# A change to a kernel

A Trainium2 kernel in raw Bass. Each change is traced through the code before it is run; then its result is given, and at the end why.

## The inputs

From the reference program:

~~~python
kernel_name = 'mk_gnn_preln_d2_gnn_r8_3df9b3'
~~~

The reference program's inputs, by name, type and shape:

~~~text
x: float32 [6250, 128]
src: int32 [106250]
dst: int32 [106250]
edge_attr_128: float32 [106250, 128]
L0_gnn_W_l1: float32 [128, 128]
L0_gnn_b_l1: float32 [128]
L0_gnn_W_r1: float32 [128, 128]
L0_gnn_W_l2: float32 [128, 128]
L0_gnn_b_l2: float32 [128]
L0_gnn_W_r2: float32 [128, 128]
L0_gnn_W_l3: float32 [128, 128]
L0_gnn_b_l3: float32 [128]
L0_gnn_W_r3: float32 [128, 128]
L1_gnn_mw1: float32 [256, 128]
L1_gnn_mb1: float32 [128]
L1_gnn_uw1: float32 [256, 128]
L1_gnn_ub1: float32 [128]
L1_gnn_uw2: float32 [128, 128]
L1_gnn_ub2: float32 [128]
~~~

## The kernel

This version passes the check below. Parts that the changes do not touch are left out, as marked.

~~~python
from contextlib import ExitStack
import concourse.bass as bass
from concourse import mybir
F32 = mybir.dt.float32
BF16 = mybir.dt.bfloat16
F16 = mybir.dt.float16
I32 = mybir.dt.int32
U32 = mybir.dt.uint32
ALU = mybir.AluOpType
ACT = mybir.ActivationFunctionType
AX_X = mybir.AxisListType.X
P = 128
N = 6250
D = 128
E = 106250
EPS = 1e-5
NTILE = -(-N // P)
NP = NTILE * P
JC = 4
CH = JC * P
NCH = -(-NTILE // JC)
JL = NTILE - (NCH - 1) * JC
BT = 3
W = 31
NT = -(-E // (P * BT)) * BT
NB = NT // BT
EP = NT * P
PAD_DST = 8191
# ... lines 29 to 36 stand in the diff
NHALF = -(-NT // HALF)
CW = 10
GT = 12
G = 100
RG = 5
NR = 9
R0 = 7
NG = NR * RG
NC = NG * GT
SPLIT = R0 * RG * GT
KW = NTILE * CW
KEYS = KW + NTILE
KS = KEYS + KEYS % 2
LB = 6
NPAIR = 4
NBANK = 3
FAR = 1.0e6
PIECE = [10, 10, 10, 10, 9]
NPIECE = len(PIECE)
RING = 2
DB = 4
# ... lines 58 to 83 left out
def ticks(l):
    n = 0
    for i in range(TICKS[l]):
        n0 = n
        while n < BLOCKS[l] and block_tick(l, n) <= i:
            n += 1
# ... lines 90 to 95 stand in the diff
def after(eng, sem, value):
    if value > 0:
        eng.wait_ge(sem, value)
def staggered(*stages):
    for at in range(NCH + max(lag for lag, _ in stages)):
        for lag, stage in stages:
# ... lines 102 to 108 stand in the diff
        def sem(name):
            return ctx.enter_context(nc.semaphore(name))
        bank = [ctx.enter_context(nc.psum_tensor(f"bank{b}", [P, 512], F32)) for b in range(8)]
        table = [nc.dram_tensor(f"table{l}", [NP, D], F32).ap() for l in range(4)]
        counts = nc.dram_tensor("counts", [NG, P, NTILE * G], F16).ap()
        ident = sb("ident", [P, P])
# ... lines 115 to 118 left out
        wl = sb("wl", [P, 3, D])
        wr = sb("wr", [P, 3, D])
        mw = sb("mw", [P, 2, D])
        uw = sb("uw", [P, 2, D])
        uw2_sb = sb("uw2_sb", [P, D])
        bcol = sb("bcol", [P, 4])
# ... lines 125 to 130 stand in the diff
        left = sb("left", [P, NT])
        key = sb("key", [P, NC])
        low = sb("low", [P, NC], F16)
        group_rel = sb("group_rel", [P, R0 * RG, GT], F16)
        place_row = sb("place_row", [P, NC], I32)
        width = sb("width", [P, NG])
        left_n = sb("left_n", [P, 1])
# ... lines 138 to 144 stand in the diff
            "p (k t w h) -> p k t w h", k=HOTS, t=BT, h=2)
        PIECES, PAIRS, LOWS, DEGS = RING * RG * PIECE[0] * G, NPAIR * KS, 2 * LB * P, DB * RG * G
        region = sb("region", [P, PIECES + PAIRS + LOWS + DEGS], BF16)
        ring = region[:, 0:PIECES].bitcast(F16).rearrange("p (q b n) -> p q b n", q=RING, b=RG)
# ... lines 149 to 151 left out
        EF, PRE = NEF * HALF * P, NPRE * BT * D
        efT = region[:, 0:2 * EF].bitcast(F32).rearrange("p (q n) -> p q n", q=NEF)
        pre = region[:, 2 * EF:2 * EF + 2 * PRE].bitcast(F32).rearrange("p (q n) -> p q n", q=NPRE)
        msg = region[:, 2 * EF + 2 * PRE:2 * EF + 4 * PRE].bitcast(F32).rearrange("p (q t d) -> p q t d", q=NPRE, t=BT)
# ... lines 156 to 159 left out
        start_f, own, carry, offset, valid, outside, real = (
            a.bitcast(F32) for a in (start_i, own_i, carry_i, offset_i, valid_i, outside_i, real_i))
        rest_rows = gath[:, 0:2 * JC, :].rearrange("p (q j) d -> p q j d", q=2)
        dense_sum = sb("dense_sum", [P, RG * G])
        SHARED = 2 * NTILE * G
        shared = sb("shared", [P, SHARED], F16)
        stage = shared[:, :].rearrange("p (g h w) -> p g h w", g=2, h=NTILE)
# ... lines 167 to 172 stand in the diff
        rstd = sb("rstd", [P, 2, JC])
        shift = sb("shift", [P, 2, JC])
        idx_left = sb("idx_left", [P, 1], I32)
        gath_left, ef_left, pre_left, msg_left = (xin[:, 0, j, :] for j in range(4))
        hot_left = z[:, 0, :]
        consts_in = sem("consts_in")
        passed = sem("passed")
        edges_in = sem("edges_in")
        const_built = sem("const_built")
        prep = sem("prep")
        PREP_PLACES, PREP_LEFT = 8, 40
        prep_act = sem("prep_act")
        left_sum = sem("left_sum")
        flag_ready = sem("flag_ready")
        gathered = [sem(f"gathered{s}") for s in range(LAPS)]
        onehot_ready = sem("onehot_ready")
        block_summed = sem("block_summed")
        added = sem("added")
        lowhot_ready = sem("lowhot_ready")
        pairhot_ready = sem("pairhot_ready")
        starts_ready = sem("starts_ready")
        starts_step = sem("starts_step")
        tile_counted = sem("tile_counted")
        counts_ready = sem("counts_ready")
        counts_out = [sem(f"counts_out{k}") for k in range(2)]
        counts_in = [sem(f"counts_in{q}") for q in range(RING)]
        piece_used = sem("piece_used")
        degree_hot_ready = sem("degree_hot_ready")
        degree_hot_used = sem("degree_hot_used")
        round_drained = sem("round_drained")
        dense_added = sem("dense_added")
        ef_in = [sem(f"ef_in{q}") for q in range(NEF)]
# ... lines 205 to 215 stand in the diff
        PARTS = ["part0_ready", "part1_ready", "rest_ready", "parts_ready"]
        USED = [LN + PARTS, CONV + PARTS, CONV + PARTS, LN + ["agg_ready", "z_mm", "z_ready", "x1_ready", "hn_turned", "row_mm", "rows_ready", "h_added", "ub2_added"],
                ["z_mm", "z_ready", "row_mm", "rows_ready"]]
        USED[1] = USED[1] + ["sums_done", "degree_ready", "inverse_ready"]
        st = [{n: sem(f"n{k}_{n}") for n in names} for k, names in enumerate(USED)]
        LEFT = ["idx", "gathered", "onehot", "summed", "added"]
        lf = [{n: sem(f"left{l}_{n}") for n in LEFT + (["ef_in", "edge_mm", "pre", "msg"] if l == 3 else [])} for l in range(4)]
# ... lines 223 to 226 left out
        def node_rows(t, c, n):
            return t[cols(c, n), :].rearrange("(j p) d -> p j d", p=P)
        def by_tile(b, n):
            return bank[b][:, 0:n * P].rearrange("p (j d) -> p j d", j=n)
        def kept(c, n):
            return acc[:, 1, cols(c, n)].rearrange("p (j d) -> p j d", j=n)
# ... lines 233 to 238 left out
        def count_bank(t):
            return bank[2 + t % NBANK][:, 0:KW].rearrange("p (h w) -> p h w", h=NTILE)
        def sum_bank(ordinal):
            return bank[6 - ordinal % 2][:, 0:RG * G]
# ... lines 243 to 249 stand in the diff
        block = ctx.enter_context(nc.Block())
        @block.sync
# ... lines 252 to 258 stand in the diff
            sp.dma_start(first_i, tile_first.to_broadcast([P, NT])).then_inc(edges_in, 16)
            sp.dma_start(first_row[:, :], dst_first).then_inc(edges_in, 16)
            sp.dma_start(src_sb[:, :], src_t).then_inc(edges_in, 16)
            for c in range(EARLY, NCH):
                load_x_chunk(c)
            for to, of in [(wl[:, :, :], WlT), (wr[:, :, :], WrT), (mw[:, :, :], mw1.rearrange("(t k) m -> k t m", t=2)),
# ... lines 265 to 267 left out
                sp.dma_start(to, of).then_inc(consts_in, 16)
            for k in range(4):
                b = ub1 if k == 3 else bl[k]
                sp.dma_start(bcol[:, k:k + 1], b.rearrange("(d o) -> d o", o=1)).then_inc(consts_in, 16)
            def write_table(l, s, ready, of):
                def stage(c, q, n):
                    sp.wait_ge(s[ready], c + 1)
                    sp.dma_start(node_rows(table[l], c, n), of(c, q, n)).then_inc(table_in[l][q], 16)
                return stage
            staggered((0, write_table(0, st[0], "hn_ready", kept_rows)))
            def load_piece(l, r, p):
                at, w = sum(PIECE[:p]), PIECE[p]
# ... lines 280 to 284 left out
            def load_edges(h):
                w = min(HALF, NT - h * HALF) * P
                after(sp, edge_mm, 2 * (h - NEF + 1))
                sp.dma_start(efT[:, h % NEF, 0:w], edge_T[:, bass.ds(h * HALF * P, w)]).then_inc(ef_in[h % NEF], 16)
            for l in range(4):
                if l < 3:
                    for r in range(ROUNDS[l]):
                        for p in range(NPIECE):
                            if l == 0 and p == 0:
                                groups = RG * (r + 1)
                                for k in range(2):
                                    sp.wait_ge(counts_out[k], 16 * ((groups + 1 - k) // 2))
                            if not (l > 0 and r == 0 and p < RING):
                                load_piece(l, r, p)
                    if l == 0:
# ... lines 300 to 307 stand in the diff
                    s = lf[l]
                    with sp.Fori(0, NT) as t:
                        sp.wait_ge(s["added"], NCH * t + 1)
                        apart(sp)
                        sp.dma_start(idx_left[:, :], src_t[:, bass.ds(t, 1)],
                                     allow_slow_non_contiguous=True).then_inc(s["idx"], 16)
                        if l == 3:
                            sp.dma_start(ef_left, edge_T[:, bass.ds(t * P, P)]).then_inc(s["ef_in"], 16)
                    sp.wait_ge(s["added"], NCH * NT + 1)
# ... lines 317 to 319 left out
                elif l == 2:
                    sp.wait_ge(piece_used, NPIECE * ROUNDS_BEFORE[3])
# ... lines 322 to 325 left out
                elif l == 2:
                    def load_x(c, q, n):
                        after(sp, st[3]["x1_ready"], c - 1)
                        sp.dma_start(xin[:, q, 0:n], node_rows(x, c, n)).then_inc(x_in[q], 16)
                    staggered((9, write_table(3, st[3], "rows_ready", rows_rows)), (0, load_x))
            def write_out(c, q, n):
                sp.wait_ge(st[4]["rows_ready"], c + 1)
                sp.dma_start(node_rows(out, c, n), rows[:, q, 0:n]).then_inc(out_written[q], 16)
            staggered((0, write_out))
            sp.wait_ge(out_written[0], 16 * -(-NCH // 2))
            sp.wait_ge(out_written[1], 16 * (NCH // 2))
        @block.gpsimd
        def _(pool):
            nc.gpsimd.memset(ident[:, :], 0.0).then_inc(const_built, 1)
            nc.gpsimd.memset(ones[:, :], 1.0).then_inc(const_built, 1)
# ... lines 341 to 347 stand in the diff
                def stage(c, q, n):
                    pool.wait_ge(s["part0_ready"], c + 1)
                    after(pool, s["parts_ready"], c - 1)
                    after(pool, s["part1_ready"], c - 1)
                    nc.gpsimd.tensor_tensor(to[:, q, 0:n], of(c, q, n), parts[:, 0, c * JC:c * JC + n, :], ALU.subtract).then_inc(s["rest_ready"], 1)
                return stage
            def third_part(s, of):
                def stage(c, q, n):
                    pool.wait_ge(s["part1_ready"], c + 1)
                    nc.gpsimd.tensor_tensor(parts[:, 2, c * JC:c * JC + n, :], of[:, q, 0:n], parts[:, 1, c * JC:c * JC + n, :],
                                            ALU.subtract).then_inc(s["parts_ready"], 1)
# ... lines 359 to 367 left out
                nc.gpsimd.tensor_tensor(kept(c, n), kept(c, n), hn[:, q, 0:n], ALU.add).then_inc(st[3]["h_added"], 1)
# ... lines 369 to 377 left out
            nc.gpsimd.memset(shared[:, :].bitcast(F32), 0.0).then_inc(starts_ready, 1)
            nc.gpsimd.memset(acc[:, 0, :], 0.0).then_inc(acc_zeroed, NCH)
            for l in range(4):
                if l == 0:
                    staggered((1, third_part(st[0], rest_rows)), (0, first_rest(st[0], kept_rows, rest_rows)))
                    pool.wait_ge(st[0]["parts_ready"], NCH)
                    pool.wait_ge(st[0]["turned"], NCH)
                    for q in range(2):
                        pool.wait_ge(table_in[0][q], 16 * -(-(NCH - q) // 2))
                    nc.gpsimd.memset(acc[:, 1, :], 0.0).then_inc(degree_zeroed, 1)
                elif l == 3:
                    staggered((5, add_ub2), (4, add_h), (0, zero(st[3])))
                elif l == 1:
                    staggered((11, third_part(st[1], hn)), (9, first_rest(st[1], rows_rows, hn)), (8, zero(st[1])), (0, at_least_one))
                else:
                    staggered((3, third_part(st[l], hn)), (0, zero(st[l])))
# ... lines 394 to 402 stand in the diff
                    for j in range(BT):
                        t = BT * (FIRST[l] + n) + j
                        pool.indirect_dma_start(
                            out=gath[:, BT * place + j, :], out_offset=None, in_=table[l],
                            in_offset=bass.IndirectOffsetOnAxis(ap=src_sb[:, t:t + 1].bitcast(U32), axis=0),
                        ).then_inc(gathered[place], 16)
                pool.wait_ge(flag_ready, 1)
                n_left = pool.value_load(left_flag[0:1, 0:1], min_val=0, max_val=EP)
                with pool.If(n_left > 0):
                    s = lf[l]
                    with pool.Fori(0, NT) as t:
                        pool.wait_ge(s["idx"], 16 * t + 16)
                        apart(pool)
                        pool.indirect_dma_start(
                            out=gath_left, out_offset=None, in_=table[l],
                            in_offset=bass.IndirectOffsetOnAxis(ap=idx_left[:, 0:1].bitcast(U32), axis=0),
# ... lines 419 to 425 stand in the diff
                    act.wait_ge(s["var_ready"], c + 1)
                    nc.scalar.activation(std[:, q, 0:n], meanvar[:, q, 0:n, 1], ACT.Sqrt, bias=eps_col[:, 0:1]).then_inc(s["std_ready"], 1)
                return stage
            def positive(c, q, n):
                act.wait_ge(st[0]["y_ready"], c + 1)
# ... lines 431 to 433 left out
                m.then_inc(st[0]["hn_ready"], 1)
            def features(s, turned, b):
                def stage(c, q, n):
                    act.wait_ge(s[turned], c + 1)
                    nc.scalar.copy(hT[:, cols(c, n)], bank[b + q][:, 0:n * P]).then_inc(s["hT_ready"], 1)
                return stage
            def second_part(s, of):
                def stage(c, q, n):
                    act.wait_ge(s["rest_ready"], c + 1)
                    nc.scalar.copy(parts[:, 1, c * JC:c * JC + n, :], of[:, q, 0:n]).then_inc(s["part1_ready"], 1)
                return stage
            def first_part(c, q, n):
                act.wait_ge(st[0]["hn_ready"], c + 1)
                nc.scalar.copy(parts[:, 0, c * JC:c * JC + n, :], kept(c, n)).then_inc(st[0]["part0_ready"], 1)
# ... lines 448 to 450 left out
            for l in range(4):
                if l == 0:
                    act.wait_ge(prep, PREP_PLACES)
                    act.wait_ge(starts_ready, 1)
                    for t in range(NC):
                        g = t // GT
                        at = act.value_load(place_row[0:1, t:t + 1], min_val=0, max_val=G - CW)
# ... lines 458 to 460 left out
                        after(act, counts_ready, t)
                        nc.scalar.copy(stage[:, g % 2, :, bass.ds(at, CW)], count_bank(t)).then_inc(counts_ready, 1)
                        if t % GT == GT - 1:
# ... lines 464 to 473 stand in the diff
                    n_left = act.value_load(left_flag[0:1, 0:1], min_val=0, max_val=EP)
                    with act.If(n_left > 0):
                        s = lf[3]
                        with act.Fori(0, NT) as t:
                            act.wait_ge(s["pre"], t + 1)
                            nc.scalar.activation(msg_left, pre_left, ACT.Silu).then_inc(s["msg"], 1)
                elif l < 2:
                    s = st[l + 1]
                    def convolved(c, q, n):
# ... lines 483 to 486 left out
                        nc.scalar.activation(to, bank[q][:, 0:n * P], ACT.Relu, bias=bcol[:, l:l + 1]).then_inc(s["z_ready"], 1)
# ... lines 488 to 492 left out
                        nc.scalar.copy(parts[:, 0, c * JC:c * JC + n, :], by_tile(2 + q, n)).then_inc(s["part0_ready"], 1)
                    staggered((4, second_part(s, hn)), (2, by_rows), (0, convolved))
                else:
                    s = st[3]
                    def convolved(c, q, n):
                        act.wait_ge(s["z_mm"], c + 1)
                        after(act, s["turned"], c - 1)
                        nc.scalar.activation(z[:, q, 0:n * P], bank[q][:, 0:n * P], ACT.Identity, bias=bcol[:, 2:3]).then_inc(s["z_ready"], 1)
# ... lines 501 to 507 left out
                    staggered((7, features(s, "hn_turned", 4)), (5, normalised), (4, deviation(s)), (0, convolved))
            s = st[4]
            def updated(c, q, n):
                act.wait_ge(s["z_mm"], c + 1)
                after(act, s["row_mm"], c - 1)
                nc.scalar.activation(z[:, q, 0:n * P], bank[q][:, 0:n * P], ACT.Silu, bias=bcol[:, 3:4]).then_inc(s["z_ready"], 1)
# ... lines 514 to 520 stand in the diff
                    after(pe, s["hT_ready"], c - 1)
                    for j in range(n):
                        m = nc.tensor.transpose(bank[b + q][:, j * P:(j + 1) * P], of(c, q, n)[:, j, :], ident[:, :])
                    m.then_inc(s[turned], 1)
                return stage
            staggered((0, turn_rows(st[0], kept_rows, "turned", 2)))
            pe.wait_ge(st[0]["hT_ready"], NCH)
            pe.wait_ge(prep, PREP_LEFT)
            nc.tensor.matmul(bank[7][:, 0:1], ones[:, :], left_n[:, :], start=True, stop=True).then_inc(left_sum, 1)
            pe.wait_ge(consts_in, 16 * 11)
            pe.wait_ge(flag_ready, 1)
            def sum_block(l, n, rows_of):
                done = BLOCKS_BEFORE[l] + n
                place, fills = slot(l, n)
# ... lines 535 to 538 left out
                for j in range(BT):
                    t = BT * place + j
                    mm = nc.tensor.matmul(summed_in(l, n)[:, 0:W], rows_of(t, j), onehot[:, n % HOTS, j, :], start=(j == 0), stop=(j == BT - 1))
                if l == 0:
                    for j in range(BT):
                        mm = nc.tensor.matmul(summed_in(l, n)[:, W:2 * W], ones_h[:, :], onehot_h[:, n % HOTS, j, :, 1], start=(j == 0), stop=(j == BT - 1))
# ... lines 545 to 547 left out
            def count_tile(t):
# ... lines 549 to 552 left out
                mm = nc.tensor.matmul(count_bank(t), low_of(t), pairhot[:, t % NPAIR, 0:KW].rearrange("p (h w) -> p h w", h=NTILE),
                                      start=True, stop=(t == 0))
                if t > 0:
                    mm = nc.tensor.matmul(count_bank(t)[:, :, 0:1], low_of(t - 1),
                                          pairhot[:, (t - 1) % NPAIR, KW:KEYS].rearrange("p (h o) -> p h o", o=1), start=False, stop=True)
                mm.then_inc(tile_counted, 1)
            def dense_step(l, d):
# ... lines 560 to 568 left out
                if hi % JC == 0 and r == 0:
                    pe.wait_ge(st[l]["parts_ready"], hi // JC + 1)
                for a in range(3):
                    mm = nc.tensor.matmul(sum_bank(ordinal).rearrange("p (b n) -> p b n", b=RG), parts[:, a, hi, :],
                                          ring[:, q, :, h * G:(h + 1) * G],
                                          start=(hi == 0 and a == 0), stop=(hi == NTILE - 1 and a == 2))
                if h == PIECE[p] - 1:
                    mm.then_inc(piece_used, 1)
                if l == 0 and hi in DEGREE_AT:
# ... lines 578 to 581 left out
                    for j in range(DB):
                        mm = nc.tensor.matmul(bank[7][:, 0:RG * G], ones_h[:, :], degree_hot[:, j].rearrange("p b n -> p (b n)"),
                                              start=(b == 0 and j == 0), stop=(b == len(DEGREE_AT) - 1 and j == DB - 1))
                    mm.then_inc(degree_hot_used, 1)
            def edge_products(n):
# ... lines 587 to 598 stand in the diff
                        count_tile(i)
                    for n in blocks:
                        sum_block(l, n, lambda t, j: gath[:, t, :])
                    for d in steps:
                        dense_step(l, d)
                if l == 3:
                    pe.wait_ge(st[3]["rows_ready"], NCH)
                    for n in range(AHEAD):
                        edge_products(n)
# ... lines 608 to 613 stand in the diff
                with pe.If(n_left > 0):
                    s = lf[l]
                    with pe.Fori(0, NT) as t:
                        if l == 3:
                            pe.wait_ge(s["ef_in"], 16 * t + 16)
                            nc.tensor.matmul(bank[5][:, 0:D], ef_left, mw[:, 1, :], start=True, stop=True).then_inc(s["edge_mm"], 1)
                            pe.wait_ge(s["msg"], t + 1)
                        else:
                            pe.wait_ge(s["gathered"], 16 * t + 16)
                        for c in range(NCH):
                            w = min(CH, NP - c * CH)
                            pe.wait_ge(s["onehot"], NCH * t + c + 1)
                            mm = nc.tensor.matmul(bank[4][:, 0:w], gath_left if l < 3 else msg_left, hot_left[:, 0:w],
                                                  start=True, stop=True)
                            if l == 0:
                                mm = nc.tensor.matmul(bank[5][:, 0:w], ones[:, :], hot_left[:, 0:w], start=True, stop=True)
                            mm.then_inc(s["summed"], 1)
# ... lines 631 to 639 left out
                def turn_features(c, q, n):
                    pe.wait_ge(s["res_ready"] if l == 1 else s["z_ready"], c + 1)
                    after(pe, s["part0_ready"] if l < 2 else s["x1_ready"], c - 1)
                    for j in range(n):
                        of = z[:, q, j * P:(j + 1) * P] if l == 2 else hT[:, c * CH + j * P:c * CH + (j + 1) * P]
                        mm = nc.tensor.transpose(bank[2 + q][:, j * P:(j + 1) * P], of, ident[:, :])
                    mm.then_inc(s["turned"], 1)
                def message_rows(c, q, n):
                    pe.wait_ge(s["hT_ready"], c + 1)
                    after(pe, s["rows_ready"], c - 1)
                    for j in range(n):
                        to = bank[6 + q][:, j * P:(j + 1) * P]
                        mm = nc.tensor.matmul(to, hT[:, c * CH + j * P:c * CH + (j + 1) * P], mw[:, 0, :], start=True, stop=True)
# ... lines 653 to 655 left out
                else:
                    staggered((8, message_rows), (6, turn_rows(s, hn_rows, "hn_turned", 4)), (2, turn_features), (0, convolve))
                    pe.wait_ge(s["hT_ready"], NCH)
            s = st[4]
            pe.wait_ge(added, BLOCKS_BEFORE[4])
            def update(c, q, n):
                after(pe, s["z_ready"], c - 1)
                nc.tensor.matmul(bank[q][:, 0:n * P], uw[:, 0, :], hT[:, cols(c, n)], start=True, stop=False)
                nc.tensor.matmul(bank[q][:, 0:n * P], uw[:, 1, :], acc[:, 0, cols(c, n)], start=False, stop=True).then_inc(s["z_mm"], 1)
            def update_rows(c, q, n):
                pe.wait_ge(s["z_ready"], c + 1)
                after(pe, s["rows_ready"], c - 1)
                for j in range(n):
                    to = bank[2 + q][:, j * P:(j + 1) * P]
                    mm = nc.tensor.matmul(to, z[:, q, j * P:(j + 1) * P], uw2_sb[:, :], start=True, stop=True)
                mm.then_inc(s["row_mm"], 1)
# ... lines 672 to 679 stand in the diff
                    of = kept(c, n)
                    for j in range(n):
                        m = nc.vector.bn_stats(stats[:, q, j, :], of[:, j, :])
                    m.then_inc(s["stats_ready"], 1)
# ... lines 684 to 689 left out
            def normalise(c, q, n):
                s = st[0]
                dve.wait_ge(s["std_ready"], c + 1)
                after(dve, s["hn_ready"], c - 1)
                nc.vector.reciprocal(rstd[:, q, 0:n], std[:, q, 0:n]).then_inc(s["rstd_ready"], 1)
                dve.wait_ge(s["rstd_ready"], c + 1)
# ... lines 696 to 702 stand in the diff
                    after(dve, s["parts_ready"], c - 1)
                    after(dve, s["part1_ready"], c - 1)
                    nc.vector.tensor_tensor(to[:, q, 0:n], of(c, q, n), parts[:, 0, c * JC:c * JC + n, :], ALU.subtract).then_inc(s["rest_ready"], 1)
# ... lines 706 to 711 left out
            def prepare():
# ... lines 713 to 730 left out
                base = first_i[:, 0:NC].rearrange("p (g t) -> p g t", t=GT)[:, :, 0:1].to_broadcast([P, NG, GT])
# ... lines 732 to 801 left out
            for l in range(4):
# ... lines 803 to 807 left out
                def add(n):
# ... lines 809 to 839 left out
                def low_hot(b):
                    if b > 1:
                        dve.wait_ge(tile_counted, LB * (b - 1) + 1)
                    of = low[:, b * LB:(b + 1) * LB].rearrange("p (j o) -> p j o", o=1).to_broadcast([P, LB, P])
                    among = iota_h[:, 0:P].rearrange("p (o n) -> p o n", o=1).to_broadcast([P, LB, P])
                    nc.vector.tensor_tensor(lowhot[:, b % 2], among, of, ALU.is_equal).then_inc(lowhot_ready, 1)
                def pair_hot(t):
                    after(dve, tile_counted, t - NPAIR + 2)
                    nc.vector.tensor_scalar(pairhot[:, t % NPAIR, :], iota_h[:, :], key[:, t:t + 1], None, ALU.is_equal).then_inc(pairhot_ready, 1)
                def hot_degree(r, b):
                    after(dve, degree_hot_used, len(DEGREE_AT) * r + b)
                    among = iota_f[:, 0:G].rearrange("p (o n) -> p o n", o=1).to_broadcast([P, RG, G])
                    for j in range(DB):
                        of = group_rel[:, RG * r:RG * (r + 1), b * DB + j:b * DB + j + 1].to_broadcast([P, RG, G])
# ... lines 854 to 859 left out
                        pair_hot(t)
                for n in range(HOTS if l < 3 else 0):
                    hot(n)
# ... lines 863 to 874 stand in the diff
                    if l == 0 and i < NC:
                        if i % LB == 0 and 0 < i < NC - LB:
                            low_hot(i // LB + 1)
# ... lines 878 to 899 left out
                if l == 0:
                    for k in range(2):
                        dve.wait_ge(counts_out[k], 16 * ((NG + 1 - k) // 2))
# ... lines 903 to 909 stand in the diff
                        add(n)
                n_left = dve.value_load(left_flag[0:1, 0:1], min_val=0, max_val=EP)
                dve.wait_ge(added, BLOCKS_BEFORE[l + 1])
                with dve.If(n_left > 0):
                    s = lf[l]
                    nc.vector.memset(hot_left, 0.0).then_inc(s["added"], 1)
                    with dve.Fori(0, NT) as t:
                        if l == 3:
                            dve.wait_ge(s["edge_mm"], t + 1)
                            dve.wait_ge(s["gathered"], 16 * t + 16)
                            nc.vector.tensor_tensor(pre_left, bank[5][:, 0:D], gath_left, ALU.add).then_inc(s["pre"], 1)
                        for c in range(NCH):
                            w = min(CH, NP - c * CH)
                            dve.wait_ge(s["added"], NCH * t + c + 1)
                            nc.vector.tensor_scalar(hot_left, iota_f[:, :], float(CH * c), left[:, bass.ds(t, 1)],
                                                    ALU.add, ALU.is_equal).then_inc(s["onehot"], 1)
                            dve.wait_ge(s["summed"], NCH * t + c + 1)
# ... lines 927 to 975 left out
            def result(c, q, n):
                dve.wait_ge(s["row_mm"], c + 1)
                dve.wait_ge(st[3]["ub2_added"], c + 1)
                after(dve, out_written[q], 16 * (c // 2))
                nc.vector.tensor_tensor(rows[:, q, 0:n], by_tile(2 + q, n), kept(c, n), ALU.add).then_inc(s["rows_ready"], 1)
            staggered((0, result))
def kernel(**inputs):
# ... lines 983 to 986 left out
    src = np.concatenate([a["src"], np.zeros(EP - E, a["src"].dtype)])
    dst = np.concatenate([a["dst"], np.full(EP - E, PAD_DST, a["dst"].dtype)])
    edge_T = np.zeros((D, EP), a["edge_attr_128"].dtype)
    edge_T[:, :E] = a["edge_attr_128"].T
    xp = np.zeros((NP, D), a["x"].dtype)
    xp[:N] = a["x"]
# ... lines 993 to 998 stand in the diff
        "edge_T": edge_T,
        "WlT": np.ascontiguousarray(np.stack([a[f"L0_gnn_W_l{k}"].T for k in (1, 2, 3)], axis=1)),
        "bl": np.stack([a[f"L0_gnn_b_l{k}"] for k in (1, 2, 3)]),
        "WrT": np.ascontiguousarray(np.stack([a[f"L0_gnn_W_r{k}"].T for k in (1, 2, 3)], axis=1)),
        "mw1": a["L1_gnn_mw1"], "mb1": a["L1_gnn_mb1"], "uw1": a["L1_gnn_uw1"], "ub1": a["L1_gnn_ub1"],
# ... lines 1004 to 1011 left out
~~~

## The check

Each version is built for the chip and then run in the instruction-level simulator with its race detector on. The run must end, and the outputs must be finite and agree with the reference within bounds. A version can fail by a data race, a semaphore race, a deadlock, NaN or inf, wrong values, a read of memory that it has not written, or a refusal by the build. The simulator fills memory that was never written with NaN and refuses most reads of bytes that still belong to an earlier tile.

## Change 1, to the kernel above

~~~diff
--- before.py
+++ after.py
@@ -29,8 +29,8 @@
 HOTS = 6
 SUM_BANKS = [2, 5, 5, 3]
 NPRE = 4
-AHEAD = 4
-EDGE_BANKS = 5
+AHEAD = 3
+EDGE_BANKS = 4
 NEF = 6
 ADD_LAG = 3
 HALF = 2 * BT
@@ -90,6 +90,22 @@
         yield i, range(n0, n), range(steps_done(l, i - 1) if i else 0, steps_done(l, i))
 EARLY = 3
 LAPS = 8
+def chunk_sem(c):
+    return c if c < EARLY else EARLY + (c - EARLY) // 2
+CHUNK_SEMS = chunk_sem(NCH - 1) + 1
+OWN_FIRST, OWN_EVERY = 34, 15
+OWN = list(range(OWN_FIRST, NB, OWN_EVERY))
+POOLED = [n for n in range(NB) if n not in OWN]
+SLAB = 7
+NSLAB = NTILE // SLAB
+SLABS = 3
+assert NSLAB * SLAB == NTILE and 2 * NSLAB < OWN_EVERY and OWN_FIRST - OWN_EVERY - 5 >= NCH + 1
+def slab_tick(k, i):
+    return OWN[k] - OWN_EVERY + 2 * i
+def slabs_at(at):
+    return [(k, i) for k in range(len(OWN)) for i in range(NSLAB) if slab_tick(k, i) == at]
+def pooled(n):
+    return sum(1 for m in OWN if m < n) * -1 + n
 def slot(l, n):
     g = BLOCKS_BEFORE[l] + n
     return g % LAPS, g // LAPS
@@ -102,7 +118,7 @@
             if 0 <= at - lag < NCH:
                 c = at - lag
                 stage(c, c % 2, JC if c < NCH - 1 else JL)
-def gnn_kernel(nc, x, src_t, dst_t, dst_first, tile_first, edge_T, WlT, bl, WrT, mw1, mb1, uw1, ub1, uw2, ub2, out):
+def gnn_kernel(nc, x, src_t, src_row, dst_t, dst_first, tile_first, edge_T, WlT, bl, WrT, mw1, mb1, uw1, ub1, uw2, ub2, out):
     with ExitStack() as ctx:
         def sb(name, shape, dt=F32):
             return ctx.enter_context(nc.sbuf_tensor(name, shape, dt))
@@ -125,6 +141,8 @@
         mb1_all = sb("mb1_all", [P, 1, D])
         ub2_all = sb("ub2_all", [P, 1, D])
         eps_col = sb("eps_col", [P, 1])
+        p_index = sb("p_index", [P, 1], I32)
+        p_col = sb("p_col", [P, 1])
         src_sb = sb("src_sb", [P, NT], I32)
         first_row = sb("first_row", [1, NB], I32)
         rel = sb("rel", [P, NB, BT])
@@ -138,7 +156,7 @@
         left_flag = sb("left_flag", [P, 1], I32)
         hT = sb("hT", [P, NP])
         acc = sb("acc", [P, 2, NA])
-        parts = sb("parts", [P, 3, NCH * JC, D], BF16)
+        parts = sb("parts", [P, 3, NTILE, D], BF16)
         gath = sb("gath", [P, LAPS * BT, D])
         onehot = sb("onehot", [P, HOTS, BT, W])
         onehot_h = onehot[:, :, :, :].rearrange("p k t w -> p (k t w)").bitcast(BF16).rearrange(
@@ -167,6 +185,12 @@
         rows, z_rows, hn, xin = (shared[:, n * 2 * 2 * CH:(n + 1) * 2 * 2 * CH].bitcast(F32).rearrange("p (q j d) -> p q j d", q=2, j=JC)
                                  for n in range(4))
         z = z_rows.rearrange("p q j d -> p q (j d)")
+        EB = BT * P
+        slab = shared[:, 0:SLABS * SLAB * EB].bitcast(BF16).rearrange("p (q h e) -> p q h e", q=SLABS, h=SLAB)
+        own_high = shared[:, 8192:8192 + EB]
+        own_src = shared[:, 8192 + EB:8192 + 3 * EB].bitcast(I32)
+        own_low_i, own_high_i, own_off = key[:, 0:EB].bitcast(I32), dense_sum[:, 0:EB].bitcast(I32), low[:, 0:EB]
+        assert SLABS * SLAB * EB <= 8192 and 8192 + 3 * EB <= SHARED
         stats = sb("stats", [P, 2, JC, 6])
         meanvar = sb("meanvar", [P, 2, JC, 2])
         std = sb("std", [P, 2, JC])
@@ -205,11 +229,16 @@
         edge_mm = sem("edge_mm")
         pre_ready = sem("pre_ready")
         msg_ready = sem("msg_ready")
+        own_src_in = sem("own_src_in")
+        own_step = sem("own_step")
+        slab_ready = sem("slab_ready")
+        slab_used = sem("slab_used")
+        u_in = [sem(f"u_in{q}") for q in range(2)]
         acc_zeroed = sem("acc_zeroed")
         degree_zeroed = sem("degree_zeroed")
         out_written = [sem("out_written0"), sem("out_written1")]
         table_in = [[sem(f"table_in{l}_{q}") for q in range(2)] for l in range(4)]
-        x_chunk_in = [sem(f"x_chunk_in{c}") for c in range(NCH)]
+        x_chunk_in = [sem(f"x_chunk_in{c}") for c in range(CHUNK_SEMS)]
         x_in = [sem("x_in0"), sem("x_in1")]
         LN = ["stats_ready", "var_ready", "std_ready", "rstd_ready", "y_ready", "hn_ready", "turned", "hT_ready"]
         CONV = ["agg_ready", "z_mm", "z_ready", "turned", "rows_ready", "res_ready"]
@@ -243,7 +272,7 @@
         def summed_in(l, n):
             return bank[n % SUM_BANKS[l]]
         def edge_bank(n):
-            return bank[SUM_BANKS[3] + n % EDGE_BANKS]
+            return bank[7] if n in OWN else bank[SUM_BANKS[3] + pooled(n) % EDGE_BANKS]
         def piece_slot(l, r, p):
             x = NPIECE * (ROUNDS_BEFORE[l] + r) + p
             return x, x % RING
@@ -252,7 +281,7 @@
         def _(sp):
             def load_x_chunk(c):
                 n = JC if c < NCH - 1 else JL
-                sp.dma_start(kept(c, n), node_rows(x, c, n)).then_inc(x_chunk_in[c], 16)
+                sp.dma_start(kept(c, n), node_rows(x, c, n)).then_inc(x_chunk_in[chunk_sem(c)], 16)
             for c in range(EARLY):
                 load_x_chunk(c)
             sp.dma_start(dst_i, dst_t).then_inc(edges_in, 16)
@@ -300,8 +329,21 @@
                         for k in range(2):
                             sp.wait_ge(counts_out[k], 16 * ((NG + 1 - k) // 2))
                 else:
+                    for q in range(2):
+                        sp.wait_ge(table_in[3][q], 16 * -(-(NCH - q) // 2))
+                    own = 0
                     for h in range(NEF, NHALF):
+                        at = 2 * (h - NEF)
+                        for c in range(at, min(at + 2, NCH)):
+                            n = JC if c < NCH - 1 else JL
+                            after(sp, st[2]["rest_ready"], NCH + c - 1 if c > 1 else 0)
+                            sp.dma_start(xin[:, c % 2, 0:n], node_rows(table[3], c, n)).then_inc(u_in[c % 2], 16)
+                        if own < len(OWN) and at >= slab_tick(own, 0) - 13:
+                            after(sp, own_step, 3 * own - 2)
+                            sp.dma_start(own_src, src_row[0:1, OWN[own] * EB:(OWN[own] + 1) * EB].to_broadcast([P, EB])).then_inc(own_src_in, 16)
+                            own += 1
                         load_edges(h)
+                    assert own == len(OWN)
                 sp.wait_ge(flag_ready, 1)
                 n_left = sp.value_load(left_flag[0:1, 0:1], min_val=0, max_val=EP)
                 with sp.If(n_left > 0):
@@ -341,7 +383,8 @@
             nc.gpsimd.memset(ones_h[:, :], 1.0)
             nc.gpsimd.memset(eps_col[:, :], EPS).then_inc(const_built, 1)
             nc.gpsimd.iota(iota_i, pattern=[[1, KS]], base=0, channel_multiplier=0).then_inc(const_built, 1)
-            pool.wait_ge(const_built, 4)
+            nc.gpsimd.iota(p_index[:, :], pattern=[[0, 1]], base=0, channel_multiplier=1).then_inc(const_built, 1)
+            pool.wait_ge(const_built, 5)
             nc.gpsimd.affine_select(out=ident[:, :], in_=ident[:, :], compare_op=ALU.not_equal, fill=1.0, base=0,
                                     pattern=[[-1, P]], channel_multiplier=1).then_inc(const_built, 1)
             def first_rest(s, of, to):
@@ -394,9 +437,12 @@
                 pool.wait_ge(table_in[l][0], 16 * -(-NCH // 2))
                 pool.wait_ge(table_in[l][1], 16 * (NCH // 2))
                 for n in range(BLOCKS[l]):
-                    place, _ = slot(l, n)
+                    if l == 3 and n in OWN:
+                        continue
+                    m = pooled(n) if l == 3 else n
+                    place, _ = slot(l, m)
                     if l == 3:
-                        after(pool, pre_ready, n - LAPS + 1)
+                        after(pool, pre_ready, m - LAPS + 1)
                     else:
                         after(pool, block_summed, BLOCKS_BEFORE[l] + n - LAPS + 1)
                     apart(pool)
@@ -419,7 +465,7 @@
                         ).then_inc(s["gathered"], 16)
         @block.scalar
         def _(act):
-            act.wait_ge(const_built, 5)
+            act.wait_ge(const_built, 6)
             nc.scalar.copy(iota_h[:, :], iota_i).then_inc(prep_act, 1)
             def deviation(s):
                 def stage(c, q, n):
@@ -464,10 +510,28 @@
                             act.wait_ge(counts_ready, t + 1)
                             act.dma_start(counts[g], stage[:, g % 2].rearrange("p h w -> p (h w)")).then_inc(counts_out[g % 2], 16)
                 elif l == 3:
+                    def u_first(c):
+                        n = JC if c < NCH - 1 else JL
+                        act.wait_ge(u_in[c % 2], 16 * (c // 2) + 16)
+                        nc.scalar.copy(parts[:, 0, c * JC:c * JC + n, :], xin[:, c % 2, 0:n]).then_inc(st[2]["part0_ready"], 1)
+                    def u_second(c):
+                        n = JC if c < NCH - 1 else JL
+                        act.wait_ge(st[2]["rest_ready"], NCH + c + 1)
+                        nc.scalar.copy(parts[:, 1, c * JC:c * JC + n, :], z_rows[:, c % 2, 0:n]).then_inc(st[2]["part1_ready"], 1)
                     for n in range(NB):
-                        act.wait_ge(pre_ready, n + 1)
+                        if n < NCH:
+                            u_first(n)
+                        if 2 <= n < NCH + 2:
+                            u_second(n - 2)
+                        m = pooled(n)
+                        if n in OWN:
+                            act.wait_ge(slab_used, NSLAB * (OWN.index(n) + 1))
+                            of = bank[7][:, 0:BT * D]
+                        else:
+                            act.wait_ge(pre_ready, m + 1)
+                            of = pre[:, m % NPRE]
                         after(act, block_summed, BLOCKS_BEFORE[3] + n - NPRE + 1)
-                        nc.scalar.activation(msg[:, n % NPRE], pre[:, n % NPRE].rearrange("p (t d) -> p t d", t=BT),
+                        nc.scalar.activation(msg[:, n % NPRE], of.rearrange("p (t d) -> p t d", t=BT),
                                              ACT.Silu).then_inc(msg_ready, 1)
                 if l == 3:
                     act.wait_ge(flag_ready, 1)
@@ -514,7 +578,7 @@
             staggered((0, updated))
         @block.tensor
         def _(pe):
-            pe.wait_ge(const_built, 5)
+            pe.wait_ge(const_built, 6)
             def turn_rows(s, of, turned, b):
                 def stage(c, q, n):
                     pe.wait_ge(s["hn_ready"], c + 1)
@@ -587,12 +651,27 @@
                 h = n // 2
                 if n % 2 == 0:
                     pe.wait_ge(ef_in[h % NEF], 16 * (h // NEF) + 16)
-                after(pe, pre_ready, n - EDGE_BANKS + 1)
+                alone = n not in OWN
+                if alone:
+                    after(pe, pre_ready, pooled(n) - EDGE_BANKS + 1)
                 for j in range(BT):
                     t = (n % 2) * BT + j
                     mm = nc.tensor.matmul(edge_bank(n)[:, j * D:(j + 1) * D], efT[:, h % NEF, t * P:(t + 1) * P],
-                                          mw[:, 1, :], start=True, stop=True)
+                                          mw[:, 1, :], start=alone, stop=alone)
                 mm.then_inc(edge_mm, 1)
+            def own_rows(k, i, tiles):
+                if k == 0 and i == 0:
+                    pe.wait_ge(st[2]["parts_ready"], 2 * NCH)
+                g = NSLAB * k + i
+                pe.wait_ge(slab_ready, g + 1)
+                for j in tiles:
+                    for h in range(SLAB):
+                        for a in range(3):
+                            mm = nc.tensor.matmul(bank[7][:, j * D:(j + 1) * D], slab[:, g % SLABS, h, j * P:(j + 1) * P],
+                                                  parts[:, a, i * SLAB + h, :], start=(i == 0 and h == 0 and a == 0),
+                                                  stop=(i == NSLAB - 1 and h == SLAB - 1 and a == 2))
+                if tiles[-1] == BT - 1:
+                    mm.then_inc(slab_used, 1)
             for l in range(4):
                 for i, blocks, steps in ticks(l):
                     if l == 0 and i < NC:
@@ -608,6 +687,12 @@
                     for n in range(NB):
                         if n + AHEAD < NB:
                             edge_products(n + AHEAD)
+                        if n in OWN:
+                            pe.wait_ge(msg_ready, n + 1)
+                        for k, i in slabs_at(n):
+                            own_rows(k, i, [0, 1])
+                        for k, i in slabs_at(n - 1):
+                            own_rows(k, i, [2])
                         pe.wait_ge(msg_ready, n + 1)
                         sum_block(3, n, lambda t, j, n=n: msg[:, n % NPRE, j, :])
                 n_left = pe.value_load(left_flag[0:1, 0:1], min_val=0, max_val=EP)
@@ -672,8 +757,9 @@
             staggered((2, update_rows), (0, update))
         @block.vector
         def _(dve):
-            dve.wait_ge(const_built, 5)
+            dve.wait_ge(const_built, 6)
             nc.vector.tensor_copy(iota_f[:, :], iota_i[:, 0:CH])
+            nc.vector.tensor_copy(p_col[:, :], p_index[:, :])
             def statistics(s, before):
                 def stage(c, q, n):
                     before(c, q, n)
@@ -696,7 +782,8 @@
                 nc.vector.scalar_tensor_tensor(out=shift[:, q, 0:n], in0=meanvar[:, q, 0:n, 0], scalar=-1.0, in1=rstd[:, q, 0:n],
                                                op0=ALU.mult, op1=ALU.mult).then_inc(s["y_ready"], 1)
             def x_loaded(c, q, n):
-                dve.wait_ge(x_chunk_in[c], 16)
+                k = chunk_sem(c)
+                dve.wait_ge(x_chunk_in[k], 16 * sum(chunk_sem(o) == k for o in range(NCH)))
             def first_rest(s, of, to):
                 def stage(c, q, n):
                     dve.wait_ge(s["part0_ready"], c + 1)
@@ -863,12 +950,47 @@
                 if l == 0:
                     hot_degree(0, 0)
                     dve.wait_ge(degree_zeroed, 1)
+                def u_rest(c):
+                    n = JC if c < NCH - 1 else JL
+                    dve.wait_ge(st[2]["part0_ready"], NCH + c + 1)
+                    after(dve, st[2]["parts_ready"], NCH + c - 1 if c > 1 else 0)
+                    nc.vector.tensor_tensor(z_rows[:, c % 2, 0:n], xin[:, c % 2, 0:n], parts[:, 0, c * JC:c * JC + n, :],
+                                            ALU.subtract).then_inc(st[2]["rest_ready"], 1)
+                def u_third(c):
+                    n = JC if c < NCH - 1 else JL
+                    dve.wait_ge(st[2]["part1_ready"], NCH + c + 1)
+                    nc.vector.tensor_tensor(parts[:, 2, c * JC:c * JC + n, :], z_rows[:, c % 2, 0:n], parts[:, 1, c * JC:c * JC + n, :],
+                                            ALU.subtract).then_inc(st[2]["parts_ready"], 1)
+                def own_keys(k):
+                    if k == 0:
+                        for q in range(2):
+                            dve.wait_ge(table_in[3][q], 16 * -(-(NCH - q) // 2))
+                        dve.wait_ge(st[3]["hn_turned"], NCH)
+                        dve.wait_ge(st[3]["h_added"], NCH)
+                        dve.wait_ge(st[2]["parts_ready"], 2 * NCH)
+                    dve.wait_ge(own_src_in, 16 * (k + 1))
+                    nc.vector.tensor_scalar(own_low_i, own_src, P - 1, None, ALU.bitwise_and)
+                    nc.vector.tensor_scalar(own_high_i, own_src, 7, None, ALU.arith_shift_right).then_inc(own_step, 1)
+                    dve.wait_ge(own_step, 3 * k + 1)
+                    nc.vector.tensor_scalar(own_off, own_low_i, p_col[:, 0:1], float(P), ALU.not_equal, ALU.mult).then_inc(own_step, 1)
+                    dve.wait_ge(own_step, 3 * k + 2)
+                    nc.vector.tensor_tensor(own_high, own_off, own_high_i, ALU.add).then_inc(own_step, 1)
+                def own_hots(k, i, hs):
+                    g = NSLAB * k + i
+                    if i == 0:
+                        dve.wait_ge(own_step, 3 * k + 3)
+                    after(dve, slab_used, g - SLABS + 1)
+                    for h in hs:
+                        m = nc.vector.tensor_scalar(slab[:, g % SLABS, h, :], own_high, float(i * SLAB + h), None, ALU.is_equal)
+                    if hs[-1] == SLAB - 1:
+                        m.then_inc(slab_ready, 1)
                 def add_features(n):
                     dve.wait_ge(edge_mm, n + 1)
-                    place, fills = slot(3, n)
+                    m = pooled(n)
+                    place, fills = slot(3, m)
                     dve.wait_ge(gathered[place], 16 * BT * (fills + 1))
-                    after(dve, msg_ready, n - NPRE + 1)
-                    nc.vector.tensor_tensor(pre[:, n % NPRE], edge_bank(n)[:, 0:BT * D],
+                    after(dve, msg_ready, POOLED[m - NPRE] + 1 if m >= NPRE else 0)
+                    nc.vector.tensor_tensor(pre[:, m % NPRE], edge_bank(n)[:, 0:BT * D],
                                             gath[:, BT * place:BT * (place + 1), :].rearrange("p t d -> p (t d)"), ALU.add).then_inc(pre_ready, 1)
                 summed = 0
                 for i, blocks, steps in ticks(l):
@@ -903,7 +1025,19 @@
                 if l == 3:
                     for n in range(NB):
                         hot(n)
-                        add_features(n)
+                        if 3 <= n < NCH + 3:
+                            u_third(n - 3)
+                        if 1 <= n < NCH + 1:
+                            u_rest(n - 1)
+                        for k, i in slabs_at(n + 5):
+                            if i == 0:
+                                own_keys(k)
+                        for k, i in slabs_at(n + 4):
+                            own_hots(k, i, [0, 1, 2, 3])
+                        for k, i in slabs_at(n + 3):
+                            own_hots(k, i, [4, 5, 6])
+                        if n not in OWN:
+                            add_features(n)
                         if n >= ADD_LAG:
                             add(n - ADD_LAG)
                     for n in range(NB - ADD_LAG, NB):
@@ -993,6 +1127,7 @@
     arrays = {
         "x": xp,
         "src_t": np.ascontiguousarray(src.reshape(-1, P).T),
+        "src_row": src.reshape(1, EP),
         "dst_t": np.ascontiguousarray(dst.reshape(NT, P).T),
         "dst_first": np.ascontiguousarray(dst[::BT * P].reshape(1, NB)),
         "tile_first": np.ascontiguousarray(dst[::P].reshape(1, NT)),
~~~

### Trace

1. Hunks in order.
- Constants: AHEAD 4→3, EDGE_BANKS 5→4.
- New OWN, POOLED, SLAB, `slab_tick`, `slabs_at`, `pooled` and `chunk_sem`.
- New argument `src_row`; new tiles `p_index` and `p_col`; `parts` shrinks from NCH*JC to NTILE tiles.
- Views in `shared` (slab, own_high, own_src), `key`, `dense_sum` and `low`.
- Five new semaphore names, and fewer `x_chunk_in`.
- `edge_bank` gives bank 7 to OWN blocks.
- SP: table 3 is reloaded into xin, `own_src` is loaded, edges as before.
- Pool: one more iota; gathers skip OWN.
- ACT: `u_first`, `u_second`, and SiLU from bank 7.
- PE: `edge_products` without start for OWN, and `own_rows`.
- DVE: `u_rest`, `u_third`, `own_keys`, `own_hots`, and add_features renumbered.
- Host: `src_row`.

2. Sizes. NTILE = 49, NCH = 13, JL = 1. NB = ceil(106250/384) = 277. OWN = 34, 49, ..., 274, which is 17 blocks. NSLAB = 7 and 7*7 = 49. The assert asks 14 < 15 and 34-15-5 = 14 >= NCH+1 = 14, so it holds with nothing to spare. `slab_tick(0, i)` = 19, 21, ..., 31.

3. Do the views fit? rows, z_rows, hn and xin take 2048 F16 elements each, 8192 in all. The slab takes 3*7*384 = 8064. own_high is 8192..8576 and own_src is 8576..9344, within SHARED = 9800. key and low have NC = 540 columns, and dense_sum has 500. All cover 384. `parts` of 49 tiles takes chunk 12 as 48:49. These close.

4. Constants. Pool now does memsets and iotas that give const_built 5 before `affine_select` makes 6. ACT, PE and DVE wait for 6. `p_index` is iota with channel_multiplier 1, so `p_col` holds the partition number.

5. `x_chunk_in`: chunks 0 to 2 have their own semaphore; chunks 3 and 4 share number 3, and so on to 11 and 12 on number 7. `x_loaded` waits 16 times the number of sharers, the full total, so no partial count can satisfy it.

6. Table 3 reload. SP waits for both `table_in[3][q]` in full, so the DRAM rows have landed. For h = 6 (at 0) it loads chunks 0 and 1; for h = 7, chunks 2 and 3, where chunk 2 waits `st[2]["rest_ready"]` >= 14. That is u_rest(0), which itself follows u_first(0). Both readers of xin slot 0 are then done, and `u_in[0]` never has two loads in flight. Chunk 12 comes at h = 12. No circular wait arises here, since u_rest(0) is at DVE trip 1 and needs only early edges.

7. What is the base of `st[2]["parts_ready"]`? Pool at l == 2 runs `staggered((3, third_part(st[l], hn)), ...)`, one increment for each of 13 chunks. The changed code agrees: u_rest(c) waits NCH + c - 1 for the third of chunk c-2. So the base is 13, and the only later increments are those of u_third, on DVE, 13 of them, to 26.

8. DVE trips of l == 3, by hand.
- n = 0: hot(0), add_features(0).
- n = 1: u_rest(0).
- n = 3: u_third(0), then u_rest(2).
- n = 13: u_third(10) makes 13+11 = 24, then u_rest(12).
- n = 14: u_third(11) makes 25. u_rest is past its range. Then `for k, i in slabs_at(n + 5)` is slabs_at(19), which returns (0, 0), so `own_keys(0)` is called.
- n = 15: would run u_third(12), since `3 <= n < NCH + 3` admits 15.

9. Does own_keys(0) pass at n = 14? Its lines for k == 0 include `dve.wait_ge(st[2]["parts_ready"], 2 * NCH)`, which is 26. The value can reach only 25: the 26th increment is attached to u_third(12), which stands later in the same DVE stream, at trip 15. The vector queue is in order, so that instruction is never issued. Could another engine supply the increment? Pool's l == 3 branch is `add_ub2, add_h, zero`, with no third_part; ACT and PE increment part0_ready, part1_ready or their own semaphores. Nobody does. DVE stops for good.

10. Is the trip arithmetic right? u_third(n-3) with n = 14 is chunk 11, and the last chunk is 12. The assert's bound NCH+1 covers u_rest's last trip, 13, but not u_third's last trip, 15. The finding stands on every schedule. PE then stalls on slab_ready and msg_ready, ACT on pre_ready, Pool on gather slots.

11. PSUM bank 7, had DVE continued. `own_rows(0, 0, [0, 1])` opens columns of j = 0 with start, closes nothing, then opens j = 1 with start in the same bank; j = 2 follows on trip 20. The Trainium skill's page "PSUM — Partial Sum Buffer" says a first matmul clears the written-bits of the whole 2 KiB bank on its quadrants, not only its columns. The next slab's j = 0 matmul has start False, finds its bit clear and overwrites slab 0's sum. Tiles 0 and 1 of an OWN block would lose source rows of node tiles 0 to 6. This is a second fault, but it lies behind the stall: PE's first own_rows waits for slab_ready 1, which needs own_hots at DVE trip 15.

12. Edge product order for OWN 34: issued at PE trip 31, after slab 5's tile 2 at trip 30 and before slab 6 at 31 and 32. The bits of all three column ranges are set by then, so it accumulates. ACT's wait `slab_used` >= 7 covers the last matmul. For the next block, own_rows(1, 0) begins at tick 34, after PE waits msg_ready 35, so bank 7 has been read.

13. pre slots: add_features(m) waits POOLED[m-4]+1 on msg_ready, which covers the reader of that pre slot. Edge banks are 3 to 6 under `pooled(n) % 4`, apart from sum banks 0 to 2 and bank 7.

14. Operands: bitwise_and and shift are int32 to int32; the `not_equal`/`mult` form yields 0 or 128 in fp16, exact; own_high is below 49 or at least 128. bf16 operands feed fp32 PSUM. No illegal operand appears in the printed lines.

15. Weighing: the bank 7 bit clearing is a fault too, but it is met only after DVE passes trip 14. The DVE wait for 26 with 25 attainable is certain and comes first. The forecast is a hang in layer 3: the vector engine waits for its own later instruction.

Verdict before the run: it deadlocks (chance of passing: 2 in 100).

### Result

The version deadlocked.

~~~text
DeadlockException: Deadlock detected!
simulate(): machine quiescent with 5 timeline(s) still parked — deadlock:
  Core 0: DVE waits for an instruction of its own.
  The program has branches, so an instruction said to be still to come may never run.
  Core 0: DVE is stuck at I-50482 (EventSemaphore, just before kernel.py:972): n2_parts_ready (Sem205) is 25 and must be >= 26. DVE I-50512 (TensorTensor, kernel.py:962) would add 1, but comes 14 instructions after this wait, on the same engine.
  Core 0: SP is stuck at I-618 (DMACopy, kernel.py:317): edge_mm (Sem140) is 18 and must be >= 20. PE I-28375 (Matmult, kernel.py:659) would add 1, but comes 7 instructions after I-28367, where PE is stuck; 258 more instructions would add to it.
  Core 0: PE is stuck at I-28367 (EventSemaphore, just before kernel.py:605): msg_ready (Sem142) is 14 and must be >= 15. ACT I-17890 (Activation, kernel.py:534) would add 1, but comes 1 instruction after I-17889, where ACT is stuck; 262 more instructions would add to it.
  Core 0: ACT is stuck at I-17889 (EventSemaphore, just before kernel.py:534): pre_ready (Sem141) is 14 and must be >= 15. DVE I-50492 (TensorTensor, kernel.py:993) would add 1, but comes 6 instructions after I-50482, where DVE is stuck; 245 more instructions would add to it.
  Core 0: PL is stuck at I-5265 (EventSemaphore, just before kernel.py:451): pre_ready (Sem141) is 14 and must be >= 15. DVE I-50492 (TensorTensor, kernel.py:993) would add 1, but comes 6 instructions after I-50482, where DVE is stuck; 245 more instructions would add to it.
~~~

## Trying a fix

Steps 8 and 9 found it: `n2_parts_ready` is 25 and DVE waits for 26 in `own_keys(0)`, ahead of its own `u_third(12)`. Only `own_hots` overwrites `z_rows` and `xin`, so the wait belongs there. Step 11's repeated start in bank 7 needs mending too.

~~~diff
--- before.py
+++ after.py
@@ -669,6 +669,6 @@
                         for a in range(3):
                             mm = nc.tensor.matmul(bank[7][:, j * D:(j + 1) * D], slab[:, g % SLABS, h, j * P:(j + 1) * P],
-                                                  parts[:, a, i * SLAB + h, :], start=(i == 0 and h == 0 and a == 0),
-                                                  stop=(i == NSLAB - 1 and h == SLAB - 1 and a == 2))
+                                                  parts[:, a, i * SLAB + h, :], start=(i == 0 and j == 0 and h == 0 and a == 0),
+                                                  stop=(i == NSLAB - 1 and j == BT - 1 and h == SLAB - 1 and a == 2))
                 if tiles[-1] == BT - 1:
                     mm.then_inc(slab_used, 1)
@@ -968,5 +968,4 @@
                         dve.wait_ge(st[3]["hn_turned"], NCH)
                         dve.wait_ge(st[3]["h_added"], NCH)
-                        dve.wait_ge(st[2]["parts_ready"], 2 * NCH)
                     dve.wait_ge(own_src_in, 16 * (k + 1))
                     nc.vector.tensor_scalar(own_low_i, own_src, P - 1, None, ALU.bitwise_and)
@@ -980,4 +979,6 @@
                     if i == 0:
                         dve.wait_ge(own_step, 3 * k + 3)
+                        if k == 0:
+                            dve.wait_ge(st[2]["parts_ready"], 2 * NCH)
                     after(dve, slab_used, g - SLABS + 1)
                     for h in hs:
~~~

`own_hots(0, 0, ...)` first runs at trip 15, after `u_third(12)` in that trip, so 26 is reachable. `own_keys` writes only `key`, `dense_sum`, `low` and `own_high`, outside the u rows. One start per OWN block leaves the bits of tiles 1 and 2 clear for their first overwrite, and later slabs add. The key arithmetic and reuse of slabs and bank 7 have not run yet; by hand their waits close, so a pass is likelier than not. Chance of passing: 77 in 100.

The patched version passed the check.

The run confirms that the wait for 26 is reachable in `own_hots` and that keys, slabs and bank 7 give right values; it was not run on a chip. The patch cures the fault, adds no order and gives up nothing. No run tested the `start` hunk alone. "Only `own_hots` overwrites `z_rows` and `xin`" is false: `u_rest` writes `z_rows` and the sync engine's `dma_start` writes `xin`. The assert's bound now fits, for `own_hots` starts one trip after `own_keys`.

## Why change 1 failed

The deciding rule, from the message and the Trainium skill's page "PSUM — Partial Sum Buffer", which calls the VectorE queue strict FIFO, is that an engine cannot pass its own wait to reach the increment it needs. A chip would hang too (not run). Before the change, `add_features` waited in layer 3 for other engines alone, and each edge product in bank 7 was a complete group, so a cleared bit cost nothing.

The trace in hindsight. The forecast was right, and by the real cause: steps 8 and 9 decided it. One detail is false, in step 10: "PE then stalls on slab_ready and msg_ready"; PE is stuck on `msg_ready` alone, at trip 14, before its first `own_rows` at trip 19. Step 11's "needs own_hots at DVE trip 15" is true but incomplete: `slab_ready` is incremented only with `[4, 5, 6]`, under `slabs_at(n + 3)`, which is trip 16. Step 11's bit-clearing fault is sound by the PSUM page, but no run reached it; the patched version lacks it, since only j == 0 starts. The result settles step 7's base of 13.

To carry over. When a software-pipelined loop gains a stage that waits for a full count from lagged stages on the same engine, compare its first trip with the last trip of the most lagged producer (in the same trip, the producer must stand first in the code), and check that any guarding assert uses that lag.
